# A change to a kernel

A Trainium2 kernel in raw Bass. Each change is traced through the code before it is run; then its result is given, and at the end why.

## The inputs

From the reference program:

~~~python
kernel_name = 'mk_adj_preln_d1_adj_r2_0b76ef'
_drawn_inputs = setup_inputs
def setup_inputs(seed: int=0):
    np.random.seed(seed)
    _w = jnp.asarray
    def _rec_inputs():
        import jax
        import jax.numpy as jnp
        _gk = jax.random.key(seed)
        x = -0.0005207 + 1.001 * jax.random.normal(jax.random.fold_in(_gk, 1), (4096, 128), jnp.float32)
        _w = (1.0 + jnp.arange(4096, dtype=jnp.float32)) ** (-0.5)
        _w = _w / _w.mean()
        _pij = jnp.clip(0.00195312 * _w[:, None] * _w[None, :], 0.0, 1.0)
        _a = jax.random.uniform(jax.random.fold_in(_gk, 2), (4096, 4096)) < _pij
        adj = _a.astype(jnp.int32)
        return (x, adj)
    x, adj = _rec_inputs()
    def _L0_gnn_setup():
        import jax, jax.numpy as jnp
        import numpy as np
        N, IN_DIM, OUT_DIM = (4096, 128, 128)
        NEG_INF = -1000000000.0
        key = jax.random.key(seed)
        k1, k2, k3, k4 = jax.random.split(key, 4)
        X = jax.random.normal(k1, (N, IN_DIM), dtype=jnp.float32)
        A = jax.random.randint(k2, (N, N), 0, 2).astype(jnp.int32)
        W_fc = jax.random.normal(k3, (IN_DIM, OUT_DIM), dtype=jnp.float32) * (1.0 / np.sqrt(IN_DIM))
        b_fc = jnp.zeros((OUT_DIM,), dtype=jnp.float32)
        w_att = jax.random.normal(k4, (2 * OUT_DIM,), dtype=jnp.float32) * (1.0 / np.sqrt(2 * OUT_DIM))
        b_att = jnp.zeros((), dtype=jnp.float32)
        return {'X': X, 'A': A, 'W_fc': W_fc, 'b_fc': b_fc, 'w_att': w_att, 'b_att': b_att}
    _L0_gnn_all = _L0_gnn_setup()
    _L0_gnn_in = {k: v for k, v in _L0_gnn_all.items() if k in ('W_fc', 'b_fc', 'w_att', 'b_att')}
    del _L0_gnn_all
    return {'x': x, 'adj': adj, 'L0_gnn_W_fc': _L0_gnn_in['W_fc'], 'L0_gnn_b_fc': _L0_gnn_in['b_fc'], 'L0_gnn_w_att': _L0_gnn_in['w_att'], 'L0_gnn_b_att': _L0_gnn_in['b_att']}
def setup_inputs(seed=0):
    import zlib
    import numpy as np
    out = dict(_drawn_inputs(seed))
    spreads = {'L0_gnn_b_fc': (0.0, 0.1)}
    factors = {}
    for name, (base, spread) in spreads.items():
        noise = np.random.default_rng([zlib.crc32(name.encode()), seed]).standard_normal(out[name].shape)
        drawn = base * np.exp(spread * noise) if base else spread * noise
        out[name] = jnp.asarray(drawn.astype(out[name].dtype))
    for name, factor in factors.items():
        out[name] = (out[name] * factor).astype(out[name].dtype)
    return out
~~~

## The kernel

This version passes the check below. Parts that the changes do not touch are left out, as marked.

~~~python
from contextlib import ExitStack
import concourse.bass as bass
from concourse import mybir
P = 128
BLOCK = 512
ALU = mybir.AluOpType
ACT = mybir.ActivationFunctionType
BF16 = mybir.dt.bfloat16
F32 = mybir.dt.float32
F32R = mybir.dt.float32r
I32 = mybir.dt.int32
AX_X = mybir.AxisListType.X
RMAX = bass.bass_isa.ReduceOp.max
NEG_INF = -1.0e9
EPS = 1.0e-5
SHIFT = 40.0
LEAST = 2.0 ** -80
MAX_SPREAD = 60.0
LOWEST_SCORE = -9.0e8
HALF_NORM = 5.7
HIGH_BITS = -4096
STEEP = 1000.0
WIDE_ROWS = 16
GROUPS = [(0, 16), (16, 6), (22, 6), (28, 4)]
BANKS = [None, [6, 0, 1, 2, 3, 4], [6, 0, 1, 2, 3, 4], [6, 0, 1, 2]]
RING = 4
MASKS = 6
STEPS = [1, 2, 2, 4]
STAGES = [(0, 4), (4, 8), (8, 16), (16, 32)]
SPANS = [(0, 8), (8, 16), (16, 32)]
def units_of(tiles):
    out = []
    for g, step in enumerate(STEPS):
        out += [(g, t, step) for t in range(0, tiles, step)]
    return out
def gnn_kernel(nc, x, adj_0, adj_1, adj_2, adj_3, adj, w_fc, w_fc_t_and_a, b_a_b_att, out):
    N, D = x.shape
    T = N // P
    PER = BLOCK // P
    CHUNKS = T // PER
    STAGE_OF = [next(k for k, (t0, t1) in enumerate(STAGES) if t0 <= t < t1) for t in range(T)]
    adj_g = [adj_0, adj_1, adj_2, adj_3]
    UNITS = units_of(T)
    FIRST = [min(n for n, u in enumerate(UNITS) if u[0] == g) for g in range(len(GROUPS))]
    COUNT = [sum(u[0] == g for u in UNITS) for g in range(len(GROUPS))]
    LAST = len(UNITS) - 1
    LAST_PAIR = LAST // 2
    LAST_GROUP = len(GROUPS) - 1
    BLOCKS = WIDE_ROWS // PER
    SINGLES = list(range(FIRST[LAST_GROUP] // 2 - 1, LAST_PAIR))
    LAST_ROW, LAST_TILES = GROUPS[LAST_GROUP]
    COLS_OF_LAST = STEPS[LAST_GROUP] * LAST_TILES * P
    PARTS = 4
    PART = COLS_OF_LAST // PARTS
    HALVED = [FIRST[LAST_GROUP], FIRST[LAST_GROUP] + 1]
    PIECES = [4, GROUPS[1][1] - 4, 4, GROUPS[2][1] - 4]
    LATE_STORES = [(16, 20, 1), (20, 24, 3), (24, LAST_ROW, 4)]
    STORES = BLOCKS + len(LATE_STORES) + LAST_TILES
    SPLITS = [(0, 1), (1, 2), (2, 4)] + [(t, t + PER) for t in range(PER, T, PER)]
    assert D == P and all(c % 4 == 0 for c in COUNT)
    def split_of(t):
        return next(i for i, (t0, t1) in enumerate(SPLITS) if t0 <= t < t1)
    COLS = [step * GROUPS[g][1] * P for g, _, step in UNITS]
    WIDE = 2 * (D + 1)
    SHARED = [n for n, u in enumerate(UNITS) if 20 <= n < LAST and n - FIRST[u[0]] >= (4 if u[0] < 3 else 1)]
    def share_of(n):
        return BLOCK if n in SHARED else 0
    def shared_before(n):
        return sum(m < n for m in SHARED)
    def local_of(n):
        return n - FIRST[UNITS[n][0]]
    def closes(n):
        g = UNITS[n][0]
        return 0 < g < LAST_GROUP and local_of(n) >= COUNT[g] - (1 if n // 2 in SINGLES else 2)
    def rows_before(g):
        return GROUPS[g][0] - WIDE_ROWS
    with ExitStack() as ctx:
        def sb(name, shape, dt):
            return ctx.enter_context(nc.sbuf_tensor(name, shape, dt))
        def sem(name):
            return ctx.enter_context(nc.semaphore(name))
        ring = sb("ring", [P, RING, 8 * BLOCK], I32)
        mask = sb("mask", [P, MASKS, 4 * BLOCK], F32R)
        mask_16 = mask[:].rearrange("p m n -> p (m n)").bitcast(BF16).rearrange("p (m n two) -> p m n two", m=MASKS, two=2)
        x_sb = sb("x_sb", [P, T, D], F32)
        relu = sb("relu", [P, T, D], F32)
        features = sb("features", [P, T, 2, D + 1], F32R)
# ... lines 88 to 150 left out
        d_scratch = nc.dram_tensor("d_scratch", [P, T], F32)
        bank = ctx.enter_context(nc.psum_tensor("bank", [P, 8, BLOCK], F32))
        DEN_BANK, OUT_BANK, SMALL_BANK = 4, 5, 7
# ... lines 154 to 158 left out
        ps_gen = bank[:, 3, 0:D]
        w_T_and_a_landed = sem("w_T_and_a_landed")
        w_landed = sem("w_landed")
        line_landed = sem("line_landed")
        x_landed = [sem(f"x_landed{k}") for k in range(len(STAGES))]
        first_landed = [sem(f"first_landed{i}") for i in range(2)]
        pair_landed = [sem(f"pair_landed{c}") for c in range(RING)]
        next_to_last_landed = sem("next_to_last_landed")
        last_landed = [sem(f"last_landed{i}") for i in range(PARTS)]
        cleared = sem("cleared")
        half_steep_ready = sem("half_steep_ready")
        ones_ready = sem("ones_ready")
        pick_set = sem("pick_set")
        constants_ready = sem("constants_ready")
        a_wide_ready = sem("a_wide_ready")
        v_in_psum = sem("v_in_psum")
        vector_chain = sem("vector_chain")
        pool_chain = sem("pool_chain")
        means_ready = sem("means_ready")
        late_means_ready = sem("late_means_ready")
        squares_ready = sem("squares_ready")
        relu_ready = sem("relu_ready")
        v_rows_ready = sem("v_rows_ready")
        lines_in_psum = sem("lines_in_psum")
        lines_ready = sem("lines_ready")
        d_ready = sem("d_ready")
        w_ready = sem("w_ready")
        w_over_std_ready = sem("w_over_std_ready")
        w_cols_ready = sem("w_cols_ready")
        weighted_ready = sem("weighted_ready")
        high_bits_ready = sem("high_bits_ready")
        high_ready = sem("high_ready")
        low_ready = sem("low_ready")
        masks_ready = sem("masks_ready")
        half_masks_ready = sem("half_masks_ready")
        shares_ready = sem("shares_ready")
        last_masks_ready = sem("last_masks_ready")
        sums_done = sem("sums_done")
        sums_copied = sem("sums_copied")
        fours_done = sem("fours_done")
        units_done = sem("units_done")
        row_sums_done = sem("row_sums_done")
        row_sums_copied = sem("row_sums_copied")
        w_parts_ready = sem("w_parts_ready")
        parts_added = sem("parts_added")
        turned = sem("turned")
        turned_ready = sem("turned_ready")
        row_products_done = sem("row_products_done")
        row_products_read = sem("row_products_read")
        bias_added = sem("bias_added")
        den_rows_ready = sem("den_rows_ready")
        den_in_psum = sem("den_in_psum")
        den_read = sem("den_read")
        products_done = sem("products_done")
        results_ready = sem("results_ready")
        last_results_ready = sem("last_results_ready")
        row_sum_ready = sem("row_sum_ready")
        mean_in_psum = sem("mean_in_psum")
        least_mean_ready = sem("least_mean_ready")
        single_landed = [sem(f"single_landed{i}") for i in range(len(SINGLES))]
        low_copied = sem("low_copied")
        last_parts_added = sem("last_parts_added")
        neg_min_ready = sem("neg_min_ready")
        neg_min_all_ready = sem("neg_min_all_ready")
        path_chosen = sem("path_chosen")
        out_stored = sem("out_stored")
        gen_d_ready = sem("gen_d_ready")
        gen_d_stored = sem("gen_d_stored")
        gen_d_landed = sem("gen_d_landed")
        gen_rows_landed = sem("gen_rows_landed")
        gen_tile_free = sem("gen_tile_free")
        gen_setup = sem("gen_setup")
        gen_relu_ready = sem("gen_relu_ready")
        gen_chain = sem("gen_chain")
        gen_scores_ready = sem("gen_scores_ready")
        gen_probs_ready = sem("gen_probs_ready")
        gen_transposed = sem("gen_transposed")
        gen_probs_T_ready = sem("gen_probs_T_ready")
        gen_products = sem("gen_products")
        gen_sums_T_ready = sem("gen_sums_T_ready")
        gen_out_in_psum = sem("gen_out_in_psum")
        gen_result_ready = sem("gen_result_ready")
        gen_out_stored = sem("gen_out_stored")
        x_v = x.rearrange("(p t) d -> p t d", p=P)
        out_v = out.rearrange("(p t) d -> p t d", p=P)
        adj_v = adj.rearrange("(p t) j -> p t j", p=P)
        def unit_landed(engine, n):
            pair = n // 2
            if pair == 0:
                engine.wait_ge(first_landed[n], 16)
            elif n == LAST - 1:
                engine.wait_ge(next_to_last_landed, 16)
            elif pair in SINGLES and n % 2 == 0:
                engine.wait_ge(single_landed[SINGLES.index(pair)], 16)
            else:
                engine.wait_ge(pair_landed[pair % RING], 16 * (pair // RING + (pair % RING > 0)))
        def mask_free(engine, n):
            before = n - MASKS
            if before < 0:
                return
            if UNITS[before][0] == 0:
                engine.wait_ge(fours_done, before // 4 + 1)
            elif closes(before):
                engine.wait_ge(row_sums_done, rows_before(UNITS[before][0] + 1))
            else:
                engine.wait_ge(units_done, sum(UNITS[m][0] > 0 and not closes(m) for m in range(before + 1)))
        block = ctx.enter_context(nc.Block())
        @block.sync
        def _(sp):
            def slot_free(pair):
                after = 2 * (pair - RING) + 2
                sp.wait_ge(masks_ready, after)
                if shared_before(after) > 0:
                    sp.wait_ge(shares_ready, shared_before(after))
            def load_x(k):
                tiles = slice(*STAGES[k])
                sp.dma_start(x_sb[:, tiles, :], x_v[:, tiles, :]).then_inc(x_landed[k], 16)
            load_x(0)
            load_x(1)
            for i in range(2):
                half = slice(i * 4 * BLOCK, (i + 1) * 4 * BLOCK)
                sp.dma_start(ring[:, 0, half], adj_g[0][0][:, half]).then_inc(first_landed[i], 16)
            load_x(2)
            for pair in range(1, LAST_PAIR):
                g, t0, step = UNITS[2 * pair]
                cols = 2 * COLS[2 * pair]
                if pair >= RING:
                    slot_free(pair)
                if pair in SINGLES:
                    half = cols // 2
                    sp.dma_start(ring[:, pair % RING, 0:half], adj_g[g][t0 // (2 * step)][:, 0:half]).then_inc(single_landed[SINGLES.index(pair)], 16)
                    sp.dma_start(ring[:, pair % RING, half:cols],
                                 adj_g[g][t0 // (2 * step)][:, half:cols]).then_inc(pair_landed[pair % RING], 16)
                else:
                    sp.dma_start(ring[:, pair % RING, 0:cols], adj_g[g][t0 // (2 * step)]).then_inc(pair_landed[pair % RING], 16)
                if pair == 2:
                    load_x(3)
            slot_free(LAST_PAIR)
            last_pair = adj_g[LAST_GROUP][COUNT[LAST_GROUP] // 2 - 1]
            sp.dma_start(ring[:, LAST_PAIR % RING, 0:COLS[LAST]], last_pair[:, 0:COLS[LAST]]).then_inc(next_to_last_landed, 16)
            for i in range(PARTS):
                cols = slice(COLS[LAST] + i * PART, COLS[LAST] + (i + 1) * PART)
                sp.dma_start(ring[:, LAST_PAIR % RING, cols], last_pair[:, cols]).then_inc(last_landed[i], 16)
            for k in range(BLOCKS):
                sp.wait_ge(results_ready, k + 1)
                rows = slice(k * PER, (k + 1) * PER)
                sp.dma_start(out_v[:, rows, :], x_sb[:, rows, :]).then_inc(out_stored, 16)
            for t0, t1, pieces in LATE_STORES:
                sp.wait_ge(row_products_read, pieces)
                sp.dma_start(out_v[:, t0:t1, :], x_sb[:, t0:t1, :]).then_inc(out_stored, 16)
            for m in range(1, LAST_TILES, 2):
                row = LAST_ROW + m
                sp.wait_ge(last_results_ready, m + 1)
                sp.dma_start(out_v[:, row, :], x_sb[:, row, :]).then_inc(out_stored, 16)
            sp.wait_ge(path_chosen, 1)
            general = sp.value_load(flag[0:1, 0:1], min_val=0, max_val=1)
            with sp.If(general != 0):
                sp.wait_ge(gen_d_ready, 1)
                sp.dma_start(d_scratch.ap(), d_logit[:]).then_inc(gen_d_stored, 16)
                sp.wait_ge(gen_d_stored, 16)
                sp.dma_start(gen_d, d_scratch.ap().rearrange("p t -> (p t)").partition_broadcast(P)).then_inc(gen_d_landed, 16)
                sp.wait_ge(out_stored, 16 * STORES)
                with sp.Fori(0, T) as s:
                    sp.wait_ge(gen_tile_free, s + 1)
                    sp.dma_start(gen_adj, adj_v[:, bass.ds(s, 1), :].rearrange("p o j -> p (o j)")).then_inc(gen_rows_landed, 16)
                    sp.dma_start(gen_x[:], x_v[:, bass.ds(s, 1), :].rearrange("p o d -> p (o d)")).then_inc(gen_rows_landed, 16)
                    sp.wait_ge(gen_result_ready, s + 1)
                    sp.dma_start(out_v[:, bass.ds(s, 1), :].rearrange("p o d -> p (o d)"), gen_x[:]).then_inc(gen_out_stored, 16)
                    sp.wait_ge(gen_out_stored, s * 16 + 16)
                    sp.sem_inc(gen_tile_free, 1)
            sp.end_ifs()
        @block.gpsimd
        def _(pool):
            nc.gpsimd.memset(ones_row[:], 1.0).then_inc(ones_ready, 1)
            nc.gpsimd.memset(half_steep[:], -0.5 * STEEP).then_inc(half_steep_ready, 1)
            nc.gpsimd.memset(ident[:], 0.0).then_inc(cleared, 1)
            nc.gpsimd.memset(pick[:], 0.0).then_inc(cleared, 1)
            nc.gpsimd.memset(w_cols[:].rearrange("p t c -> p (t c)").bitcast(F32), 0.0).then_inc(cleared, 1)
            pool.wait_ge(w_T_and_a_landed, 16)
            nc.gpsimd.tensor_copy(a_wide[:], a_cols.unsqueeze(2).to_broadcast([P, 2, P])).then_inc(a_wide_ready, 1)
            pool.wait_ge(a_wide_ready, 1)
            pool.wait_ge(cleared, 3)
            for q in range(4):
                nc.gpsimd.memset(pick[32 * q:32 * q + 32, q:q + 1], 1.0).then_inc(pick_set, 1)
            pool.wait_ge(pick_set, 4)
            nc.gpsimd.affine_select(out=ident[:], in_=ident[:], compare_op=ALU.not_equal, fill=1.0, base=0,
                                    pattern=[[-1, P]], channel_multiplier=1).then_inc(constants_ready, 1)
            for k, (t0, t1) in enumerate(STAGES):
                tiles = slice(t0, t1)
                pool.wait_ge(w_ready, k + 1)
                nc.gpsimd.tensor_copy(w_cols[:, tiles, 0], w_j[:, tiles]).then_inc(pool_chain, 1)
                pool.wait_ge(pool_chain, 3 * k + 1)
                nc.gpsimd.tensor_tensor(w_rest[:, tiles], w_j[:, tiles], w_cols[:, tiles, 0], ALU.subtract).then_inc(pool_chain, 1)
                pool.wait_ge(pool_chain, 3 * k + 2)
                nc.gpsimd.tensor_copy(w_cols[:, tiles, 1], w_rest[:, tiles]).then_inc(pool_chain, 1)
                pool.wait_ge(pool_chain, 3 * k + 3)
                nc.gpsimd.tensor_tensor(w_cols[:, tiles, 2], w_rest[:, tiles], w_cols[:, tiles, 1], ALU.subtract).then_inc(w_cols_ready, 1)
            pool.wait_ge(neg_min_ready, 1)
            nc.gpsimd.partition_all_reduce(neg_min_all[:], neg_min[:], P, RMAX).then_inc(neg_min_all_ready, 1)
        @block.scalar
        def _(act):
            act.dma_start(w_T_and_a[:], w_fc_t_and_a).then_inc(w_T_and_a_landed, 16)
            act.dma_start(line[:], b_a_b_att.unsqueeze(0)).then_inc(line_landed, 16)
            act.dma_start(w_sb[:], w_fc).then_inc(w_landed, 16)
            def weigh(u):
                t0, t1 = SPLITS[u]
                if u >= 2:
                    act.wait_ge(low_ready, u - 1)
                for t in range(t0, t1):
                    at = slice((t - t0) * D, (t - t0 + 1) * D)
                    last = nc.scalar.activation(weighted[:, u % 2, at], relu[:, t, :], ACT.Copy, scale=w_over_std[:, t:t + 1])
                last.then_inc(weighted_ready, 1)
            def take_high(u):
                t0, t1 = SPLITS[u]
                act.wait_ge(high_bits_ready, u + 1)
                nc.scalar.copy(features[:, t0:t1, 0, 0:D],
                               high_bits[:, u % 2, 0:(t1 - t0) * D].bitcast(F32).rearrange("p (t d) -> p t d", d=D)).then_inc(high_ready, 1)
            def relu_tiles(t0, t1):
                for t in range(t0, t1):
                    nc.scalar.activation(relu[:, t, :], x_sb[:, t, :], ACT.Relu, bias=neg_mean[:, t:t + 1]).then_inc(relu_ready, 1)
            LATE = SPANS[1][0]
            def late_means(t0, t1):
                if t0 in (SPANS[1][0], SPANS[2][0]):
                    act.wait_ge(x_landed[STAGE_OF[t0]], 16)
                for t in range(t0, t1):
                    nc.scalar.activation(features[:, t, 1, 0:D], x_sb[:, t, :], ACT.Copy, scale=-1.0 / D,
                                         accum_out=neg_mean[:, t:t + 1]).then_inc(late_means_ready, 1)
            def late_squares(t0, t1):
                for t in range(t0, t1):
                    act.wait_ge(late_means_ready, t - LATE + 1)
                    nc.scalar.activation(features[:, t, 0, 0:D], x_sb[:, t, :], ACT.Square, bias=neg_mean[:, t:t + 1],
                                         accum_out=var[:, t:t + 1]).then_inc(squares_ready, 1)
            def row_weights_of(k):
                tiles = slice(*STAGES[k])
                act.wait_ge(d_ready, k + 1)
                nc.scalar.activation(w_j[:, tiles], d_raw[:, tiles], ACT.Exp, bias=shift_minus_bound[:]).then_inc(w_ready, 1)
# ... lines 395 to 436 left out
            def share(n):
                begin, cols = n % 2 * COLS[n], COLS[n]
                part = share_of(n)
                unit_landed(act, n)
                mask_free(act, n)
                nc.scalar.activation(mask[:, n % MASKS, cols - part:cols], ring[:, n // 2 % RING, begin + cols - part:begin + cols],
                                     ACT.Sigmoid, bias=half_steep[:], scale=STEEP).then_inc(shares_ready, 1)
            def copy_row_sums(g):
                if g == 1:
                    act.wait_ge(products_done, BLOCKS)
                else:
                    act.wait_ge(turned, 2 * (g - 1))
                for b in range(GROUPS[g][1]):
                    act.wait_ge(row_sums_done, rows_before(g) + b + 1)
                    nc.scalar.copy(sums[:, b, :], bank[:, BANKS[g][b], 0:WIDE]).then_inc(row_sums_copied, 1)
            def copy_turned(k):
                tiles = PIECES[k]
                act.wait_ge(turned, k + 1)
                if k == 0:
                    act.wait_ge(den_in_psum, 1)
                else:
                    act.wait_ge(row_products_done, k)
                nc.scalar.activation(turned_sums[:, 0:tiles * P], bank[:, OUT_BANK, 0:tiles * P], ACT.Identity,
                                     bias=least_mean[:]).then_inc(turned_ready, 1)
            act.wait_ge(half_steep_ready, 1)
            for n in SHARED:
                g, local = UNITS[n][0], local_of(n)
                if g > 0 and n == SHARED[shared_before(FIRST[g])]:
                    if g == 1:
                        act.wait_ge(mean_in_psum, 1)
                        nc.scalar.activation(least_mean[:], ps_mean[:, 0:1], ACT.Copy, scale=LEAST).then_inc(least_mean_ready, 1)
                        act.wait_ge(least_mean_ready, 1)
                        for b in range(BLOCKS):
                            act.wait_ge(sums_done, b + 1)
                            nc.scalar.activation(sums_T[:, b, :], bank[:, b, :], ACT.Identity, bias=least_mean[:]).then_inc(sums_copied, 1)
                        act.wait_ge(fours_done, COUNT[0] // 4)
                        nc.scalar.copy(den_rows[:], bank[:, DEN_BANK, :]).then_inc(den_rows_ready, 1)
                    else:
                        copy_row_sums(g - 1)
                share(n)
                if (g, local) in ((2, 7), (3, 3)):
                    copy_turned(2 * (g - 2))
                if (g, local) in ((2, 11), (3, 5)):
                    copy_turned(2 * (g - 2) + 1)
            act.wait_ge(turned, 4)
            for b in range(LAST_TILES):
                act.wait_ge(row_sums_done, rows_before(LAST_GROUP) + b + 1)
                nc.scalar.copy(sums[:, b, D:WIDE], bank[:, BANKS[LAST_GROUP][b], D:WIDE]).then_inc(low_copied, 1)
            for m in range(LAST_TILES):
                act.wait_ge(turned, 4 + m + 1)
                nc.scalar.activation(sums[:, m, 0:D], bank[:, BANKS[LAST_GROUP][m], 0:P], ACT.Identity,
                                     bias=least_mean[:]).then_inc(turned_ready, 1)
            for m in range(0, LAST_TILES, 2):
                row = LAST_ROW + m
                act.wait_ge(last_results_ready, m + 1)
                act.dma_start(out_v[:, row, :], x_sb[:, row, :]).then_inc(out_stored, 16)
            act.wait_ge(path_chosen, 1)
            general = act.value_load(flag[0:1, 0:1], min_val=0, max_val=1)
            with act.If(general != 0):
                with act.Fori(0, T) as s:
                    act.wait_ge(gen_scores_ready, s + 1)
                    nc.scalar.activation(gen_prob, gen_score, ACT.Exp, bias=gen_neg_max[:],
                                         accum_out=gen_sum[:]).then_inc(gen_probs_ready, 1)
                    for k in range(CHUNKS):
                        act.wait_ge(gen_transposed, s * CHUNKS + k + 1)
                        if k >= 2:
                            act.wait_ge(gen_products, s * CHUNKS + k - 1)
                        nc.scalar.copy(weighted[:, k % 2, :], ps_transposed[k % 2]).then_inc(gen_probs_T_ready, 1)
                    act.wait_ge(gen_products, s * CHUNKS + CHUNKS)
                    nc.scalar.copy(gen_sums_T, ps_gen_sums).then_inc(gen_sums_T_ready, 1)
            act.end_ifs()
            act.wait_ge(out_stored, 16 * STORES)
        @block.vector
        def _(dve):
            chain = [0]
            def link(ins):
                chain[0] += 1
                ins.then_inc(vector_chain, 1)
                dve.wait_ge(vector_chain, chain[0])
            def mask_unit(n):
                begin = n % 2 * COLS[n]
                cols = COLS[n] - share_of(n)
                unit_landed(dve, n)
                mask_free(dve, n)
                half = 0
                if n in HALVED:
                    half = 2 * LAST_TILES * P
                    nc.vector.tensor_scalar(mask[:, n % MASKS, 0:half], ring[:, n // 2 % RING, begin:begin + half], 0.0, None,
                                            ALU.is_gt).then_inc(half_masks_ready, 1)
                nc.vector.tensor_scalar(mask[:, n % MASKS, half:cols], ring[:, n // 2 % RING, begin + half:begin + cols], 0.0, None,
                                        ALU.is_gt).then_inc(masks_ready, 1)
            def mask_quarter(n, i):
                if i == 0:
                    unit_landed(dve, n)
                    mask_free(dve, n)
                cols = slice(i * BLOCK, (i + 1) * BLOCK)
                last = nc.vector.tensor_scalar(mask[:, n % MASKS, cols], ring[:, n // 2 % RING, (n % 2 * 4 + i) * BLOCK:(n % 2 * 4 + i + 1) * BLOCK],
                                               0.0, None, ALU.is_gt)
                if i == 3:
                    last.then_inc(masks_ready, 1)
            def stats_of(t):
                if t == STAGES[1][0]:
                    dve.wait_ge(x_landed[1], 16)
                return nc.vector.bn_stats(stats[:, t, :], x_sb[:, t, :])
            def dot_of(t):
                if t == 0:
                    dve.wait_ge(v_rows_ready, 1)
                dve.wait_ge(relu_ready, t + 1)
                return nc.vector.scalar_tensor_tensor(out=features[:, t, 1, 0:D], in0=relu[:, t, :], scalar=1.0, in1=v_rows[:, 1, :],
                                                      op0=ALU.mult, op1=ALU.mult, accum_out=d_dot[:, t:t + 1])
            def sum_of_halves():
                tiles = slice(*SPANS[0])
                return nc.vector.tensor_tensor(neg_mean[:, tiles], stats[:, tiles, 4], stats[:, tiles, 1], ALU.add)
            def negative_mean():
                tiles = slice(*SPANS[0])
                return nc.vector.tensor_scalar(neg_mean[:, tiles], neg_mean[:, tiles], -0.5, None, ALU.mult)
            def deviations(k, between):
                tiles = slice(*SPANS[k])
                def step(ins, i):
                    chain[0] += 1
                    ins.then_inc(vector_chain, 1)
                    between(i)
                    dve.wait_ge(vector_chain, chain[0])
                if k == 0:
                    nc.vector.tensor_tensor(mean_diff[:, tiles], stats[:, tiles, 4], stats[:, tiles, 1], ALU.subtract)
                    link(nc.vector.tensor_tensor(var[:, tiles], stats[:, tiles, 2], stats[:, tiles, 5], ALU.add))
                    nc.vector.scalar_tensor_tensor(out=mean_diff[:, tiles], in0=mean_diff[:, tiles], scalar=0.25, in1=mean_diff[:, tiles],
                                                   op0=ALU.mult, op1=ALU.mult)
                    link(nc.vector.tensor_scalar(var[:, tiles], var[:, tiles], 1.0 / D, EPS, ALU.mult, ALU.add))
                    step(nc.vector.tensor_tensor(var[:, tiles], var[:, tiles], mean_diff[:, tiles], ALU.add), 0)
                else:
                    dve.wait_ge(squares_ready, tiles.stop - SPANS[1][0])
                    step(nc.vector.tensor_scalar(var[:, tiles], var[:, tiles], 1.0 / D, EPS, ALU.mult, ALU.add), 0)
                nc.vector.tensor_scalar(minus_half_var[:, tiles], var[:, tiles], -0.5, None, ALU.mult)
                step(nc.vector.tensor_scalar(seed[:, tiles], var[:, tiles].bitcast(I32), 1, None, ALU.logical_shift_right), 1)
                step(nc.vector.tensor_scalar(rstd[:, tiles].bitcast(I32), seed[:, tiles], -1.0, float(0x5F3759DF), ALU.mult, ALU.add), 2)
                for i in range(3, 12, 3):
                    step(nc.vector.tensor_tensor(newton[:, tiles], rstd[:, tiles], rstd[:, tiles], ALU.mult), i)
# ... lines 575 to 577 left out
            def between_0(i):
                if i == 5:
                    dve.wait_ge(v_rows_ready, 1)
                    nc.vector.scalar_tensor_tensor(out=product, in0=v_rows[:, 1, :], scalar=0.0, in1=v_rows[:, 1, :],
                                                   op0=ALU.max, op1=ALU.mult, accum_out=dst_square[:])
                elif 6 <= i < 10:
                    dot_of(i - 6)
                elif i == 10:
                    mask_quarter(0, 0)
            def between_1(i):
                if i < 8:
                    dot_of(8 + i)
            def between_2(i):
                if i < 4:
                    dot_of(16 + i)
                elif i < 8:
                    mask_quarter(12, i - 4)
                else:
                    dot_of(12 + i)
            def scores(k, last_dot=None):
                tiles = slice(*STAGES[k])
                if last_dot is not None:
                    link(last_dot)
                nc.vector.tensor_tensor(d_raw[:, tiles], d_dot[:, tiles], rstd[:, tiles], ALU.mult).then_inc(d_ready, 1)
            def row_weights(k):
                tiles = slice(*STAGES[k])
                dve.wait_ge(w_ready, k + 1)
                nc.vector.tensor_tensor(w_over_std[:, tiles], w_j[:, tiles], rstd[:, tiles], ALU.mult).then_inc(w_over_std_ready, 1)
            def split(u):
                t0, t1 = SPLITS[u]
                cols = (t1 - t0) * D
                dve.wait_ge(weighted_ready, u + 1)
                if u >= 2:
                    dve.wait_ge(high_ready, u - 1)
                nc.vector.tensor_scalar(high_bits[:, u % 2, 0:cols], weighted[:, u % 2, 0:cols].bitcast(I32), HIGH_BITS, None,
                                        ALU.bitwise_and).then_inc(high_bits_ready, 1)
                dve.wait_ge(high_bits_ready, u + 1)
                nc.vector.tensor_tensor(features[:, t0:t1, 1, 0:D], weighted[:, u % 2, 0:cols].rearrange("p (t d) -> p t d", d=D),
                                        high_bits[:, u % 2, 0:cols].bitcast(F32).rearrange("p (t d) -> p t d", d=D),
                                        ALU.subtract).then_inc(low_ready, 1)
            def inverse_of(g):
                r0, width = GROUPS[g]
                rows = slice(r0, r0 + width)
                if g == 0:
# ... lines 622 to 625 left out
                    dve.wait_ge(den_read, 1)
                else:
                    if g < LAST_GROUP:
                        dve.wait_ge(row_sums_copied, rows_before(g + 1))
# ... lines 630 to 632 left out
            def add_parts(g, tiles):
                dve.wait_ge(row_sums_copied, rows_before(g) + tiles[-1] + 1)
                for b in tiles:
                    last = nc.vector.tensor_tensor(sums[:, b, 0:D], sums[:, b, 0:D], sums[:, b, D + 1:WIDE - 1], ALU.add)
                if tiles[-1] in (3, GROUPS[g][1] - 1):
                    last.then_inc(parts_added, 1)
            def products_into(rows, in_bank):
                dve.wait_ge(bias_added, rows[-1] // PER + 1)
                for m, row in enumerate(rows):
                    last = nc.vector.scalar_tensor_tensor(out=x_sb[:, row, :], in0=bank[:, in_bank, m * D:(m + 1) * D],
                                                          scalar=inv_den[:, row:row + 1], in1=x_sb[:, row, :],
                                                          op0=ALU.mult, op1=ALU.add)
                return last
            def block_result(k):
                rows = range(k * PER, (k + 1) * PER)
                dve.wait_ge(products_done, k + 1)
                products_into(rows, (OUT_BANK, SMALL_BANK)[k % 2]).then_inc(results_ready, 1)
            def piece_result(k):
                r0 = GROUPS[1 + k // 2][0] + (4 if k % 2 else 0)
                rows = range(r0, r0 + PIECES[k])
                dve.wait_ge(row_products_done, k + 1)
                products_into(rows, SMALL_BANK).then_inc(row_products_read, 1)
# ... lines 655 to 705 left out
            for n in range(20, LAST):
# ... lines 707 to 721 left out
                for c in {32: [0], 33: [1], 34: [2], 35: [3], 52: [4], 53: [5], 54: [6], 55: [7]}.get(n, []):
                    rows = x_sb[:, c * PER:(c + 1) * PER, :]
                    nc.vector.tensor_tensor(rows, rows, b_row.unsqueeze(1).to_broadcast([P, PER, D]), ALU.add).then_inc(bias_added, 1)
                if n == 22:
# ... lines 726 to 728 left out
                if n in range(22, 22 + CHUNKS):
                    for i in range(PER):
                        t = (n - 22) * PER + i
                        if n == 22:
                            last = nc.vector.tensor_scalar(row_sum[:, i, :], relu[:, t, :], rstd[:, t:t + 1], None, ALU.mult)
                        else:
                            last = nc.vector.scalar_tensor_tensor(out=row_sum[:, i, :], in0=relu[:, t, :], scalar=rstd[:, t:t + 1],
                                                                  in1=row_sum[:, i, :], op0=ALU.mult, op1=ALU.add)
# ... lines 737 to 793 left out
            for m in range(LAST_TILES):
                row = LAST_ROW + m
                dve.wait_ge(row_products_done, 4 + m + 1)
                nc.vector.scalar_tensor_tensor(out=x_sb[:, row, :], in0=bank[:, BANKS[LAST_GROUP][m], 0:D], scalar=inv_den[:, row:row + 1],
                                               in1=x_sb[:, row, :], op0=ALU.mult, op1=ALU.add).then_inc(last_results_ready, 1)
            dve.wait_ge(path_chosen, 1)
            general = dve.value_load(flag[0:1, 0:1], min_val=0, max_val=1)
# ... lines 801 to 839 left out
        def _(pe):
# ... lines 841 to 847 left out
            def masks_of(n):
                if n < LAST:
                    pe.wait_ge(masks_ready, n + 1)
                if n in SHARED:
                    pe.wait_ge(shares_ready, shared_before(n + 1))
# ... lines 853 to 867 left out
            def bank_free(g, b):
                of = BANKS[g][b]
                if g > 1:
                    pe.wait_ge(row_sums_copied, rows_before(g - 1) + BANKS[g - 1].index(of) + 1)
                elif of < BLOCKS:
                    pe.wait_ge(sums_copied, of + 1)
                elif of == DEN_BANK:
                    pe.wait_ge(den_rows_ready, 1)
            def row_sum_of(n, i, b):
                g, t0, _ = UNITS[n]
                t = t0 + i
                if t == 0:
                    bank_free(g, b)
                at = (b * STEPS[g] + i if n == LAST else i * GROUPS[g][1] + b) * P
                last = nc.tensor.matmul(bank[:, BANKS[g][b], 0:WIDE], mask[:, n % MASKS, at:at + P],
                                        features[:, t, :, :].rearrange("p h d -> p (h d)"), start=(t == 0), stop=(t == T - 1))
                if t == T - 1:
                    last.then_inc(row_sums_done, 1)
                return last
            def by_tiles(n):
                g, _, step = UNITS[n]
                if n in HALVED:
                    pe.wait_ge(half_masks_ready, HALVED.index(n) + 1)
                else:
                    masks_of(n)
                for i in range(step):
                    if n in HALVED and i == 2:
                        masks_of(n)
                    for b in range(GROUPS[g][1]):
                        last = row_sum_of(n, i, b)
                last.then_inc(units_done, 1)
            def by_rows(units):
                g, _, step = UNITS[units[0]]
                for n in units:
                    masks_of(n)
                for b in range(GROUPS[g][1]):
                    for n in units:
                        for i in range(step):
                            last = row_sum_of(n, i, b)
                if not closes(units[-1]):
                    last.then_inc(units_done, len(units))
            def denominators(first):
                pe.wait_ge(w_cols_ready, STAGE_OF[UNITS[first][1] + 3] + 1)
                if first == 0:
                    pe.wait_ge(lines_ready, 1)
                for n in range(first, first + 4):
                    t = UNITS[n][1]
                    for q in range(BLOCKS):
                        last = nc.tensor.matmul(bank[32 * q:32 * q + 32, DEN_BANK, :], w_cols[:, t, :],
                                                mask_16[:, n % MASKS, q * BLOCK:(q + 1) * BLOCK, 1],
                                                start=(t == 0), stop=(t == T - 1), tile_position=(0, 32 * q))
                last.then_inc(fours_done, 1)
            def den_columns():
                pe.wait_ge(den_rows_ready, 1)
                for m in range(PER):
                    last = nc.tensor.matmul(bank[:, SMALL_BANK, m * BLOCKS:(m + 1) * BLOCKS], den_rows[:, m * P:(m + 1) * P], pick[:],
                                            start=True, stop=True)
                last.then_inc(den_in_psum, 1)
            def products(k):
                pe.wait_ge(sums_copied, k + 1)
                if k == 1:
                    pe.wait_ge(den_read, 1)
                if k >= 2:
                    pe.wait_ge(results_ready, k - 1)
                for m in range(PER):
                    last = nc.tensor.matmul(bank[:, (OUT_BANK, SMALL_BANK)[k % 2], m * D:(m + 1) * D], sums_T[:, k, m * P:(m + 1) * P], w_sb[:],
                                            start=True, stop=True)
                last.then_inc(products_done, 1)
            def turn(k):
                pe.wait_ge(parts_added, k + 1)
                if k == 0:
                    pe.wait_ge(results_ready, BLOCKS)
                else:
                    pe.wait_ge(turned_ready, k)
                first = 4 if k % 2 else 0
                for m in range(PIECES[k]):
                    last = nc.tensor.transpose(bank[:, OUT_BANK, m * P:(m + 1) * P], sums[:, first + m, 0:D], ident[:])
                last.then_inc(turned, 1)
            def row_products(k):
                pe.wait_ge(turned_ready, k + 1)
                if k == 0:
                    pe.wait_ge(results_ready, BLOCKS)
                else:
                    pe.wait_ge(row_products_read, k)
                for m in range(PIECES[k]):
                    last = nc.tensor.matmul(bank[:, SMALL_BANK, m * D:(m + 1) * D], turned_sums[:, m * P:(m + 1) * P], w_sb[:],
                                            start=True, stop=True)
                last.then_inc(row_products_done, 1)
            for n in range(0, LAST - 1, 2):
                g, local = UNITS[n][0], local_of(n)
                if g == 0:
                    block_sums(n)
                    if n == FIRST[1] - 2:
                        pe.wait_ge(row_sum_ready, 1)
                        nc.tensor.matmul(ps_mean, row_sum[:, 0, :], ones_over_n, start=True, stop=True).then_inc(mean_in_psum, 1)
                    block_sums(n + 1)
                    if n % 4 == 2:
                        denominators(n - 2)
                elif g < LAST_GROUP and (local == 0 or closes(n)):
                    by_rows([n, n + 1])
                elif closes(n + 1):
                    by_tiles(n)
                    by_rows([n + 1])
                else:
                    by_tiles(n)
                    by_tiles(n + 1)
                if g == 0 and n == 30:
                    pe.wait_ge(w_parts_ready, 1)
                    pe.wait_ge(constants_ready, 1)
                    pe.wait_ge(w_landed, 16)
                if g == 1:
                    if local == 0:
                        den_columns()
                    if local in (4, 6, 8, 10):
                        products((local - 4) // 2)
                if g == 2:
                    if local in (4, 8):
                        turn((local - 4) // 4)
                    if local in (6, 10):
                        row_products((local - 6) // 4)
                if g == 3:
                    if local == 0:
                        turn(2)
                    if local == 2:
                        row_products(2)
                        turn(3)
                    if local == 4:
                        row_products(3)
            by_tiles(LAST - 1)
            for b in range(LAST_TILES):
                pe.wait_ge(last_masks_ready, b * PARTS // LAST_TILES + 1)
                for i in range(STEPS[LAST_GROUP]):
                    row_sum_of(LAST, i, b)
            def last_product(m):
                pe.wait_ge(turned_ready, 4 + m + 1)
                nc.tensor.matmul(bank[:, BANKS[LAST_GROUP][m], 0:D], sums[:, m, 0:D], w_sb[:], start=True, stop=True).then_inc(row_products_done, 1)
            for m in range(LAST_TILES):
                pe.wait_ge(last_parts_added, m + 1)
                nc.tensor.transpose(bank[:, BANKS[LAST_GROUP][m], 0:P], sums[:, m, 0:D], ident[:]).then_inc(turned, 1)
            for m in range(LAST_TILES):
                last_product(m)
            pe.wait_ge(path_chosen, 1)
            general = pe.value_load(flag[0:1, 0:1], min_val=0, max_val=1)
            pe.wait_ge(out_stored, 16 * STORES)
            with pe.If(general != 0):
                with pe.Fori(0, T) as s:
                    pe.wait_ge(gen_probs_ready, s + 1)
                    pe.wait_ge(gen_tile_free, s + 1)
                    prob = gen_prob.rearrange("m (p t) -> m t p", t=T)
                    for k in range(CHUNKS + 1):
                        if k < CHUNKS:
                            if k >= 2:
                                pe.wait_ge(gen_probs_T_ready, s * CHUNKS + k - 1)
                            for q in range(PER):
                                last = nc.tensor.transpose(ps_transposed[k % 2][:, q * P:(q + 1) * P],
                                                           prob[:, k * PER + q, :], ident[:])
                            last.then_inc(gen_transposed, 1)
                        if k >= 1:
                            j = k - 1
                            pe.wait_ge(gen_probs_T_ready, s * CHUNKS + j + 1)
                            for q in range(PER):
                                last = nc.tensor.matmul(ps_gen_sums, relu[:, j * PER + q, :], weighted[:, j % 2, q * P:(q + 1) * P],
                                                        start=(j == 0 and q == 0), stop=(j == CHUNKS - 1 and q == PER - 1))
                            last.then_inc(gen_products, 1)
                    pe.wait_ge(gen_sums_T_ready, s + 1)
                    nc.tensor.matmul(ps_gen, gen_sums_T, w_sb[:], start=True, stop=True).then_inc(gen_out_in_psum, 1)
            pe.end_ifs()
def kernel(x, adj, L0_gnn_W_fc, L0_gnn_b_fc, L0_gnn_w_att, L0_gnn_b_att):
    import numpy as np
    import concourse.bacc as bacc
    from concourse.bass_utils import run_bass_kernel_spmd
    x, adj = np.asarray(x), np.asarray(adj)
    w, b = np.asarray(L0_gnn_W_fc), np.asarray(L0_gnn_b_fc)
    a, b_att = np.asarray(L0_gnn_w_att), np.asarray(L0_gnn_b_att)
    n, d = x.shape
    tiles = n // P
    adj_t = adj.reshape(P, tiles, P, tiles).transpose(3, 2, 1, 0).reshape(tiles, P, n)
    parts = {}
    for g, (r0, width) in enumerate(GROUPS):
        step = 2 * STEPS[g]
        part = adj_t[:, :, r0 * P:(r0 + width) * P].reshape(tiles // step, step, P, width * P)
        part = np.ascontiguousarray(part.transpose(0, 2, 1, 3)).reshape(tiles // step, P, 2, STEPS[g] * width * P)
        if g == len(GROUPS) - 1:
            by_rows = part[-1, :, 1, :].reshape(P, STEPS[g], width, P).transpose(0, 2, 1, 3)
            part[-1, :, 1, :] = by_rows.reshape(P, STEPS[g] * width * P)
        parts[f"adj_{g}"] = part.reshape(tiles // step, P, step * width * P)
    arrays = {
        "x": x, **parts, "adj": adj, "w_fc": w,
        "w_fc_t_and_a": np.ascontiguousarray(np.concatenate([w.T, a.reshape(2, d).T], axis=1)),
        "b_a_b_att": np.concatenate([b, a, b_att.reshape(1)]),
    }
    nc = bacc.Bacc("TRN2", target_bir_lowering=False, num_devices=1)
    ins = [nc.dram_tensor(k, v.shape, mybir.dt.from_np(v.dtype), kind="ExternalInput").ap() for k, v in arrays.items()]
    out = nc.dram_tensor("out", x.shape, mybir.dt.from_np(x.dtype), kind="ExternalOutput").ap()
    gnn_kernel(nc, *ins, out)
    return run_bass_kernel_spmd(nc, [arrays], core_ids=[0]).results[0]["out"]
~~~

## The check

Each version is built for the chip and then run in the instruction-level simulator with its race detector on. The run must end, and the outputs must be finite and agree with the reference within bounds. A version can fail by a data race, a semaphore race, a deadlock, NaN or inf, wrong values, a read of memory that it has not written, or a refusal by the build. The simulator fills memory that was never written with NaN and refuses most reads of bytes that still belong to an earlier tile. The race detector takes semaphore waits and drains, with what follows from them, as order. Queue order serves between TensorE's matmuls and transposes, except in the row-tile case below; on another engine it does not order a compute instruction's write after an earlier compute instruction's read, whatever the distance. It also counts as data races, when nothing orders them, two engines on one PSUM bank and 32-partition quadrant, reads included; two matmuls from different row tiles of one tiling mode into one bank and quadrant; and two Pool instructions in which different Q7 cores both read or both write the same 16 partitions, the cores being counted from each operand's start partition. A wait on an engine's compute instruction covers its earlier compute instructions. Most reads of SBUF or PSUM bytes last written under another tensor's name are refused, padding included.

## Change 1, to the kernel above

~~~diff
--- before.py
+++ after.py
@@ -1008,7 +1008,7 @@
                 last_product(m)
             pe.wait_ge(path_chosen, 1)
             general = pe.value_load(flag[0:1, 0:1], min_val=0, max_val=1)
-            pe.wait_ge(out_stored, 16 * STORES)
+            pe.wait_ge(out_stored, 16 * (STORES - 2))
             with pe.If(general != 0):
                 with pe.Fori(0, T) as s:
                     pe.wait_ge(gen_probs_ready, s + 1)
~~~

### Trace

1. The diff has one hunk, in the TensorE program, after `general = pe.value_load(...)`. The wait `pe.wait_ge(out_stored, 16 * STORES)` becomes `pe.wait_ge(out_stored, 16 * (STORES - 2))`. It touches only the semaphore `out_stored`; no buffer, bank, shape or index changes.

2. Numbers first. `BLOCKS = WIDE_ROWS // PER` is 16 // 4 = 4, `LATE_STORES` has 3 entries, and `LAST_TILES` is 4. So `STORES` = 4 + 3 + 4 = 11. The old threshold is 176; the new one is 144, nine stores' worth.

3. Who increments `out_stored`? On SP, `for k in range(BLOCKS)` gives 4 DMAs, `for t0, t1, pieces in LATE_STORES` gives 3, and `for m in range(1, LAST_TILES, 2)` gives 2 (m = 1, 3). On ACT, `for m in range(0, LAST_TILES, 2)` gives 2 (m = 0, 2). That is 9 + 2 = 11 stores, 16 each, 176 in total. The old wait therefore needed every increment there is, so only one set of increments could meet it.

4. Is the changed wait executed for these inputs? It stands before `with pe.If(general != 0)`, so it runs whatever the flag holds. Only the SP copy of the wait is inside an If. The wait is met in every run.

5. Can it hang? The total reaches 176 and no clear of `out_stored` is printed, so 144 is reached. A deadlock from this line is excluded by the count.

6. Which increments can make 144? Nine complete stores give it. SP's nine alone would: 4 blocks, 3 late stores, rows 29 and 31. So would SP's first seven plus ACT's rows 28 and 30. So would eight from SP plus one from ACT. Partial sums also serve, since each DMA climbs in steps of its engines' completions.

7. Does something order these stores so that only one set is possible? SP issues each store after `results_ready`, `row_products_read` or `last_results_ready`, but no printed SP line waits on `out_stored` between two of them. ACT issues its two after `last_results_ready` at 1 and 3. Those waits order the reads of `x_sb` after VectorE, not one store's completion before another's. The Trainium skill's page on DMA says completion is not FIFO per issuing engine, and that with DMAs in flight sharing one semaphore a wait can be filled by a later one's early engine completions. Thus the last stores, for rows 28 to 31, are mutually unordered and come from two queues.

8. Might another wait on TensorE already cover all the stores, leaving the new threshold trivially satisfied? The preceding one is `pe.wait_ge(path_chosen, 1)`. Its increment is in omitted lines. No printed VectorE line waits on `out_stored`, though; the later VectorE lines are partly left out. The final SP and ACT waits at `16 * STORES` come after or beside this one and signal nothing to TensorE before it. `last_product` waits on `turned_ready`, which precedes the row 28 to 31 results, since VectorE needs `row_products_done` for them. So the stores of those rows can only start after TensorE's products, and they are open when the wait is entered.

9. Consequence for data: on the general path TensorE next waits for `gen_probs_ready` and `gen_tile_free`. SP loads a tile only after its own full `sp.wait_ge(out_stored, 16 * STORES)`. `gen_x` and `gen_adj` are filled behind that wait, and TensorE writes only PSUM, which no store reads. The last row results read `bank[:, BANKS[LAST_GROUP][m], 0:D]`, and what orders general-path transposes after them passes through `gen_probs_ready`, hence ACT and VectorE; parts of that code are omitted. No data race follows from the printed lines. Values of `out` are unchanged, because ACT still ends on `act.wait_ge(out_stored, 16 * STORES)`.

10. Weighing: deadlock is excluded by 176 against 144, wrong values and NaN by untouched arithmetic, and build refusal by the fact that only an immediate changed. What remains is certain on every schedule: a wait at 144 on a semaphore that eleven DMAs from two queues raise to 176, with different nine-store sets able to meet it. The forecast is that the race detector reports a semaphore race on `out_stored` at TensorE's wait.

Verdict before the run: it fails with a semaphore race (chance of passing: 6 in 100).

### Result

The version failed with a semaphore race.

~~~text
SemaphoreRace: PE (I-2667) waits for semaphore $177 out_stored >= 144, which can be met by SP (I-156) (incremented it to 16), SP (I-158) (incremented it to 32), SP (I-160) (incremented it to 48), SP (I-162) (incremented it to 64), SP (I-164) (incremented it to 80), SP (I-166) (incremented it to 96), SP (I-168) (incremented it to 112), Activation (I-657) (incremented it to 128), SP (I-170) (incremented it to 144) and also by SP (I-160) (incremented it to 48), SP (I-162) (incremented it to 64), SP (I-164) (incremented it to 80), SP (I-166) (incremented it to 96), SP (I-168) (incremented it to 112), Activation (I-657) (incremented it to 128), SP (I-170) (incremented it to 144), Activation (I-659) (incremented it to 160), SP (I-172) (incremented it to 176): on hardware the wait may pass after either.
~~~

## Trying a fix

Steps 6 and 7 already found this fault. The message's PE (I-2667) is the changed wait at 144 on `out_stored`. Its first set leaves out Activation (I-659) and SP (I-172), and its second leaves out SP (I-156) and SP (I-158).

~~~diff
--- before.py
+++ after.py
@@ -487,4 +487,5 @@
                 nc.scalar.activation(sums[:, m, 0:D], bank[:, BANKS[LAST_GROUP][m], 0:P], ACT.Identity,
                                      bias=least_mean[:]).then_inc(turned_ready, 1)
+            act.wait_ge(out_stored, 16 * (STORES - 2))
             for m in range(0, LAST_TILES, 2):
                 row = LAST_ROW + m
~~~

ACT now issues its two stores only after SP's nine have brought `out_stored` to 144. Those nine are the only set that meets either wait at 144, and ACT's increments come after them. SP's nine need no ACT store, so no cycle arises, and the total stays 176 for the full waits, including any in left-out lines. The remaining risk is an order that the old TensorE wait supplied to left-out general-path code. Chance of passing: 93 in 100.

The patched version passed the check.

The pass confirms that with ACT's stores behind SP's nine the wait at 144 has one possible set; the patched version was not run on a chip. The patch cures the race and keeps the lowered threshold, but it adds an order between stores that touch different rows. ACT's rows 28 and 30 are now issued only after all nine of SP's stores have landed. A separate semaphore for ACT's two stores, with the full waits taking both semaphores, would not need that order (not run).

## Why change 1 failed

A wait for a count on a semaphore shared by several DMAs in flight needs one possible set: an uncounted DMA's increment is safe only when ordered after the wait, or after the increments that the wait counted. The checker's message rests on this, and the Trainium skill's page on DMA supports it, since completion is not FIFO per issuing engine. Before the change the wait took the whole total, so no increment was left uncounted.

On a chip the early pass looks harmless: SP loads `gen_adj` and `gen_x` only behind its own full wait, and TensorE writes only PSUM, which no store reads. The general path is partly left out and no chip run exists (not run), so this is likely, not proven.

The trace in hindsight. Step 7, with the counts of steps 3 and 6, decided it, and those counts hold.

Step 8 is false in "they are open when the wait is entered". The printed lines show only that those stores may be open, since nothing printed holds TensorE until they land and nothing keeps them unfinished; `path_chosen` is incremented in left-out lines.

Step 7 stressed rows 28 to 31. The freedom is wider, as the message's second set omits the first two block stores. Step 9 rested partly on left-out general-path code. Its finding of no data race is consistent with the patched version's pass, where TensorE waits for SP's nine stores and not for ACT's two.

To carry over. When a wait on a semaphore shared by several DMAs is lowered below the total of their increments, count every increment and check that each one the wait does not count is ordered after the wait, or after the increments that it counts. Issue order on SP or ACT does not do that.
